# A change to a kernel

A Trainium2 kernel in raw Bass. Each change is traced through the code before it is run; then its result is given, and at the end why.

## The inputs

From the reference program:

~~~python
kernel_name = 'mk_audio_tower_d1_tok_audfeat256_r4_84e5c6'
~~~

The reference program's inputs, by name, type and shape:

~~~text
x: float32 [32, 256, 64]
L0_tok_w: float32 [64]
L0_tok_b: float32 [1]
L0_attn_Wq: float32 [64, 64]
L0_attn_bq: float32 [64]
L0_attn_Wk: float32 [64, 64]
L0_attn_bk: float32 [64]
L0_attn_Wv: float32 [64, 64]
L0_attn_bv: float32 [64]
L0_attn_Wo: float32 [64, 64]
L0_attn_bo: float32 [64]
L0_ffn_gamma: float32 [64]
L0_ffn_beta: float32 [64]
L0_ffn_Wr: float32 [64, 8]
L0_ffn_br: float32 [8]
L0_ffn_W1: float32 [8, 64, 128]
L0_ffn_b1: float32 [8, 128]
L0_ffn_W2: float32 [8, 128, 64]
L0_ffn_b2: float32 [8, 64]
~~~

## The kernel

This version passes the check below. Parts that the changes do not touch are left out, as marked.

~~~python
import concourse.bass as bass
from concourse import mybir
from concourse.alu_op_type import AluOpType as ALU
from contextlib import ExitStack
def audio_tower_kernel(
    nc: bass.Bass,
    x: bass.AP,
    tok_w: bass.AP,
    tok_b: bass.AP,
    Wq: bass.AP,
    bq: bass.AP,
    Wk: bass.AP,
# ... lines 13 to 26 left out
):
# ... lines 28 to 31 left out
    B, N, D = x.shape
    S = out.shape[1]
    P = 128
    T = N // P
    R = 2
    Q = S // R
    NE, HID = W1.shape[0], W1.shape[2]
    UB = 4
    UNITS = B // UB
    TU = UB * T
    C = 2 * S
    G = 4
    MB = 3
    VX = D + 2
    SCALE = float(D) ** -0.5
    EPS = 1e-5
    STAT = 6
    x_rows = x.rearrange("b (p t) d -> p b (t d)", t=T)
    out_rows = out.rearrange("b (p r) d -> p b (r d)", r=R)
    mixd = nc.dram_tensor("mixd", (UNITS, 2 * NE, C), fp32).ap()
    scored = nc.dram_tensor("scored", (UNITS, UB * N), fp32).ap()
    rdend = nc.dram_tensor("rdend", (UNITS, 2 * G, Q), fp32).ap()
    rstd2d = nc.dram_tensor("rstd2d", (UNITS, 2 * G, Q), fp32).ap()
    ctx = ExitStack()
    with ctx:
        def sb(name, shape, dt=fp32):
            return ctx.enter_context(nc.sbuf_tensor(name, shape, dt))
        def sem(name):
            return ctx.enter_context(nc.semaphore(name))
        ident = sb("ident", [P, P])
# ... lines 62 to 67 stand in the diff
        falling = sb("falling", [Q, NE])
        tok_col = sb("tok_col", [D, 2])
        wb_bc = sb("wb_bc", [P, D + 1])
        w_bc, b_col = wb_bc[:, 0:D], wb_bc[:, D:D + 1]
        bo_col = sb("bo_col", [P, 1])
# ... lines 73 to 88 left out
        gamma_col = sb("gamma_col", [P, 1])
        beta_col = sb("beta_col", [D, 1])
        wr_raw = sb("wr_raw", [P, NE])
        wr_bd = sb("wr_bd", [P, 2, NE])
        br_bc = sb("br_bc", [Q, NE])
# ... lines 94 to 99 stand in the diff
        w2_sb = sb("w2_sb", [HID, NE, D])
        b2_nat = sb("b2_nat", [NE, 2 * D])
        b2_col = sb("b2_col", [P, NE])
        X = sb("X", [P, B, T * D])
        xw = [sb(f"xw{i}", [P, TU, D]) for i in range(2)]
# ... lines 105 to 119 left out
        XZ = [sb(f"XZ{i}", [P, TU, D]) for i in range(2)]
# ... lines 121 to 123 left out
        pick = [sb(f"pick{i}", [P, TU, S]) for i in range(2)]
        H = sb("H", [P, UNITS, C])
        zT = [sb(f"zT{i}", [P, C]) for i in range(2)]
        qT = sb("qT", [P, 2, S])
        kT = sb("kT", [P, 2, S])
        v = [sb(f"v{i}", [Q, 2, R, 2, VX]) for i in range(2)]
        nmax = [sb(f"nmax{i}", [Q, 2 * R]) for i in range(2)]
        E = [sb(f"E{i}", [Q, 2, R, S]) for i in range(2)]
        den = [sb(f"den{i}", [Q, 2, 2, R]) for i in range(2)]
        rden = sb("rden", [Q, 2 * G])
        rden_q = sb("rden_q", [Q, 2 * G])
        rden_qk = sb("rden_qk", [Q, 2 * G])
        rdenT = sb("rdenT", [2 * G, Q])
        rdbc = sb("rdbc", [P, C])
        ET = [sb(f"ET{i}", [Q, 2, R * S]) for i in range(2)]
        OT = sb("OT", [P, C])
        attn = sb("attn", [P, C])
        sq2 = sb("sq2", [P, C])
        veps2 = sb("veps2", [Q, 2 * G])
        rstd2 = sb("rstd2", [Q, 2 * G])
        rstd2T = sb("rstd2T", [2 * G, Q])
        rbc2 = sb("rbc2", [P, C])
        uT = sb("uT", [P, UNITS, C])
        lg = sb("lg", [Q, 2 * G, NE])
        is1 = sb("is1", [Q, 2 * G, NE])
        pr1 = sb("pr1", [Q, 2 * G, NE])
        top2 = sb("top2", [Q, 2 * G])
        is2 = sb("is2", [Q, 2 * G, NE])
        pr2 = sb("pr2", [Q, 2 * G, NE])
        sel2 = sb("sel2", [Q, 2 * G, NE])
        gap = sb("gap", [Q, 2 * G])
        tanh = sb("tanh", [Q, 2 * G])
        lean = sb("lean", [Q, 2 * G, NE])
        mix = sb("mix", [Q, 2 * G, NE])
        mT = sb("mT", [2 * NE, C])
        mb = [sb(f"mb{i}", [P, NE, C]) for i in range(MB)]
        hid = [sb(f"hid{i}", [HID, 2, C]) for i in range(4)]
        ye = [sb(f"ye{i}", [P, C]) for i in range(4)]
        acc = [sb(f"acc{i}", [P, C]) for i in range(4)]
        warm = sb("warm", [HID, 1])
        y = [sb(f"y{i}", [Q, 2, 2, R, D]) for i in range(4)]
        PD = [ctx.enter_context(nc.psum_tensor(f"PD{i}", [P, 2, 512], fp32)) for i in range(4)]
        z_ps = hT_ps = OT_ps = PD[0][:, 0, 0:C]
        tie_ps = PD[0][:, 1, 0:3 * P]
        rank_ps = [PD[0][:, 1, 3 * P + TU * i:3 * P + TU * (i + 1)] for i in range(2)]
# ... lines 169 to 179 stand in the diff
        back_ps = PD[3][0:Q, 1, :]
        last_ps = [PD[3][0:Q, 1, 0:2 * P], PD[2][0:Q, 0, 0:2 * P]]
        line0_ps = PD[1][:, :, :]
        wb_ps = PD[2][:, 1, 0:D + 1]
        def scratch(i):
            return PD[0][0:Q, 1, i * 64:(i + 1) * 64].rearrange("p (g e) -> p g e", e=NE)
        lg_ps, sel1_s, lg2_s, both_s, diff_s = (scratch(i) for i in range(5))
        top1_s, pm1_s, pm2_s = (PD[0][0:Q, 1, 320 + 8 * i:328 + 8 * i] for i in range(3))
        fall_s = PD[0][0:Q, 1, C:C + NE]
        wqT_ps, wkT_ps, woT_ps = PD[3][:, 0, 0:D], PD[3][:, 0, D:2 * D], PD[3][0:D, 0, 2 * D:3 * D]
# ... lines 190 to 197 stand in the diff
        pool_prep, pe_prep, act_prep, dve_prep = sem("pool_prep"), sem("pe_prep"), sem("act_prep"), sem("dve_prep")
        xw0_ok, line0_ok = sem("xw0_ok"), sem("line0_ok")
        xw_ok, sc_ok, scoreTp_ok, scoreT_ok, scored_ok = (
            sem("xw_ok"), sem("sc_ok"), sem("scoreTp_ok"), sem("scoreT_ok"), sem("scored_ok"))
        expneg_ok, gate_ok, xg_ok, cmp_ok, pick_ok = sem("expneg_ok"), sem("gate_ok"), sem("xg_ok"), sem("cmp_ok"), sem("pick_ok")
        srow_in = [sem(f"srow_in{i}") for i in range(2)]
        hTp_ok, hT_ok = sem("hTp_ok"), sem("hT_ok")
        stat_ok, spread_ok, inv_ok, xz_ok, zp_ok, z_ok = (
            sem("stat_ok"), sem("spread_ok"), sem("inv_ok"), sem("xz_ok"), sem("zp_ok"), sem("z_ok"))
        SPREAD = 8
        qkp_ok, vp_ok, q_ok, k_ok, v_ok = sem("qkp_ok"), sem("vp_ok"), sem("q_ok"), sem("k_ok"), sem("v_ok")
        S_ok, max_ok, exp_ok, ETp_ok, ET_ok, OTp_ok, OT_ok = (
            sem("S_ok"), sem("max_ok"), sem("exp_ok"), sem("ETp_ok"), sem("ET_ok"), sem("OTp_ok"), sem("OT_ok"))
        rd_step, rdenTp_ok, rdenT_ok, rdend_ok, rd_in, attn_ok, h1_ok = (
            sem("rd_step"), sem("rdenTp_ok"), sem("rdenT_ok"), sem("rdend_ok"), sem("rd_in"), sem("attn_ok"), sem("h1_ok"))
        c2p_ok, sq2_ok, var2p_ok, veps2_ok, rstd2_ok = sem("c2p_ok"), sem("sq2_ok"), sem("var2p_ok"), sem("veps2_ok"), sem("rstd2_ok")
        rstd2Tp_ok, rstd2T_ok, rstd2d_ok, rb2_in, u_ok = (
            sem("rstd2Tp_ok"), sem("rstd2T_ok"), sem("rstd2d_ok"), sem("rb2_in"), sem("u_ok"))
        lgp_ok, top, tanh_ok, mTp_ok, mT_ok, mixd_ok = (
            sem("lgp_ok"), sem("top"), sem("tanh_ok"), sem("mTp_ok"), sem("mT_ok"), sem("mixd_ok"))
        mb_in = [[sem(f"mb_in{i}_{h}") for h in range(2)] for i in range(MB)]
        TOP = 17
        hidp_ok, hid_ok, yp_ok, ye_ok, acc_ok = sem("hidp_ok"), sem("hid_ok"), sem("yp_ok"), sem("ye_ok"), sem("acc_ok")
        backp_ok, y_ok = sem("backp_ok"), sem("y_ok")
        stored = [sem(f"stored{i}") for i in range(4)]
        last_ok, last_y_ok = [sem(f"last_ok{i}") for i in range(2)], sem("last_y_ok")
# ... lines 224 to 229 left out
        def cols(pr, qt=0, n=1):
            c0 = pr * S + qt * Q
            return slice(c0, c0 + n * Q)
        halves = [slice(p * D, (p + 1) * D) for p in range(2)]
# ... lines 234 to 238 left out
        def read_mix(queue, n, half):
# ... lines 240 to 243 left out
            for i, p in enumerate(halves):
# ... lines 245 to 248 left out
        def _(sp):
# ... lines 250 to 252 left out
            for p in halves:
# ... lines 254 to 258 left out
            def write_scores(u):
                sp.wait_ge(scoreT_ok, u)
# ... lines 261 to 267 left out
            def spread(dst, line, done):
                for i, p in enumerate(halves):
                    sp.dma_start(dst[p, :], line[i * G:(i + 1) * G, :].rearrange("g q -> (g q)").partition_broadcast(D))\
                        .then_inc(done, 16)
            def write_den(u):
                sp.wait_ge(rdenT_ok, u + 1)
# ... lines 274 to 279 left out
            def write_std2(u):
                sp.wait_ge(rstd2T_ok, u + 1)
                sp.dma_start(rstd2d[u], rstd2T[:, :]).then_inc(rstd2d_ok, 16)
            def read_std2(u):
                sp.wait_ge(rstd2d_ok, 16 * (u + 1))
                if u >= 1:
                    sp.wait_ge(u_ok, u)
                spread(rbc2, rstd2d[u], rb2_in)
# ... lines 288 to 294 left out
            for p in halves:
# ... lines 296 to 300 left out
            for p in halves:
                sp.dma_start(wr_raw[p, :], Wr).then_inc(ffn_in, 16)
# ... lines 303 to 305 left out
            for p in halves:
                sp.dma_start(w1_raw[p, :, :], W1.rearrange("e d h -> d e h")).then_inc(w1_in, 16)
            for p in halves:
                sp.dma_start(gamma_col[p, :], gamma.unsqueeze(1)).then_inc(late_in, 16)
# ... lines 310 to 349 left out
            for pr, done in enumerate((y_ok, last_y_ok)):
# ... lines 351 to 357 left out
        def _(pool):
# ... lines 359 to 365 left out
            pool.iota(row_no[:, :], pattern=[[1, R], [R, Q]], base=0, channel_multiplier=0,
                      allow_small_or_imprecise_dtypes=True).then_inc(pool_prep, 1)
            pool.affine_select(out=ident[:, :], in_=ident[:, :], compare_op=ALU.not_equal, fill=1.0,
# ... lines 369 to 372 left out
            def weigh(u):
# ... lines 374 to 376 left out
                pool.tensor_tensor(xw[u % 2][:, :, :], X[:, tile(u), :].rearrange("p b (t d) -> p (b t) d", d=D),
                                   w_bc[:, None, :].to_broadcast([P, TU, D]), ALU.mult).then_inc(xw_ok, 1)
            def apply_gate(u):
# ... lines 380 to 384 left out
                pool.tensor_tensor(x_u, x_u, gate[u % 2][:, :, None].to_broadcast([P, TU, D]), ALU.mult).then_inc(xg_ok, 1)
            def inverse_std(u):
# ... lines 387 to 389 left out
                pool.tensor_tensor(inner[:, :], st[:, :, 2], st[:, :, 5], ALU.add).then_inc(spread_ok, 1)
                pool.wait_ge(spread_ok, done + 1)
                pool.tensor_tensor(apart2[:, :], apart[:, :], apart[:, :], ALU.mult).then_inc(spread_ok, 1)
                pool.wait_ge(gate_ok, 2 * u + 1)
                pool.tensor_tensor(plus2[:, :], one_plus[u % 2][:, :], one_plus[u % 2][:, :], ALU.mult).then_inc(spread_ok, 1)
                pool.wait_ge(spread_ok, done + 4)
                pool.tensor_scalar(eps_g[:, :], plus2[:, :], 4.0 * EPS, 1e30, ALU.mult, ALU.min).then_inc(spread_ok, 1)
                pool.wait_ge(spread_ok, done + 5)
                pool.tensor_tensor(outer[:, :], apart2[:, :], eps_g[:, :], ALU.add).then_inc(spread_ok, 1)
                pool.wait_ge(spread_ok, done + 6)
                pool.tensor_scalar(outer16[:, :], outer[:, :], 16.0, None, ALU.mult).then_inc(spread_ok, 1)
                pool.wait_ge(spread_ok, done + 7)
                pool.tensor_tensor(spread64[:, :], outer16[:, :], inner[:, :], ALU.add).then_inc(spread_ok, 1)
# ... lines 403 to 406 left out
            def normalise(u):
# ... lines 408 to 411 left out
                pool.tensor_tensor(XZ[u % 2][:, :, :], x_u, inv[:, :, None].to_broadcast([P, TU, D]), ALU.mult).then_inc(xz_ok, 1)
            def inverse_std2(u):
                pool.wait_ge(veps2_ok, u + 1)
                if u >= 1:
                    pool.wait_ge(rstd2Tp_ok, u)
                pool.tensor_tensor(rstd2[:, :], veps2[:, :], neg_half[0:Q, :], ALU.pow).then_inc(rstd2_ok, 1)
            def scale_out(u):
                pool.wait_ge(OT_ok, u + 1)
                pool.wait_ge(rd_in, 32 * (u + 1))
                if u >= 1:
                    pool.wait_ge(h1_ok, u)
                pool.tensor_tensor(attn[:, :], OT[:, :], rdbc[:, :], ALU.mult).then_inc(attn_ok, 1)
            def residual(u):
                pool.wait_ge(attn_ok, u + 1)
                pool.wait_ge(hT_ok, u + 1)
                pool.tensor_tensor(H[:, u, :], H[:, u, :], attn[:, :], ALU.add).then_inc(h1_ok, 1)
            def gather(k):
                n, e = divmod(k, NE)
                pool.wait_ge(ye_ok, k + 1)
                if e == 0:
                    pool.wait_ge(h1_ok, n + 1)
# ... lines 433 to 436 left out
                pool.tensor_tensor(acc[n % 4][:, :], H[:, n, :] if e == 0 else acc[n % 4][:, :], ye[k % 4][:, :], ALU.add)\
# ... lines 438 to 466 left out
            for i in range(4):
# ... lines 468 to 472 left out
                pool.tensor_tensor(acc[3][:, S:C], acc[3][:, S:C], ye[i][:, S:C], ALU.add).then_inc(last_ok[1], 1)
        @block.scalar
        def _(act):
# ... lines 476 to 480 left out
            def centre_weights():
                act.wait_ge(w_in, 48)
                for i, w in enumerate((wq_nat, wk_nat, wv_nat)):
                    if i >= 1:
                        act.wait_ge(flat_ok, i)
                    act.activation(flat[:, :], w[:, 0, :], ACT.Copy, scale=-1.0 / D,
                                   accum_out=neg_mean[:, i:i + 1]).then_inc(flat_ok, 1)
                for i, w in enumerate((wq_nat, wk_nat, wv_nat)):
                    act.wait_ge(flat_ok, i + 1)
                    act.activation(w_cen[i][:, :, :], w[:, :, :], ACT.Identity, bias=neg_mean[:, i:i + 1]).then_inc(cen_ok, 1)
            def prepare_attn():
                act.wait_ge(pe_prep, 1)
                act.wait_ge(dve_prep, 2)
                act.activation(woT[:, :], woT_ps, ACT.Copy).then_inc(act_prep, 1)
                for i, p in enumerate(halves):
                    act.activation(wq_bd[p, p], wqT_ps[p, :], ACT.Copy)
                    act.activation(wk_bd[p, p], wkT_ps[p, :], ACT.Copy)
                    act.activation(wv_bd[p, i, D:D + 1], wqT_ps[p, 0:1], ACT.Copy)
                    act.activation(wv_bd[p, i, D + 1:VX], wkT_ps[p, 0:1], ACT.Copy)
                act.wait_ge(pe_prep, 2)
                for i, p in enumerate(halves):
                    act.activation(wv_bd[p, i, 0:D], wv_ps[p, :], ACT.Copy)
                act.activation(vbias[:, 0:D], bv_ps, ACT.Copy).then_inc(act_prep, 1)
                act.activation(bq_col[:, :], bq_raw[:, :], ACT.Copy, scale=SCALE).then_inc(act_prep, 1)
# ... lines 505 to 511 stand in the diff
                    act.wait_ge(gate_ok, 2 * u)
                act.activation(expneg[:, :], score[u % 3][:, :], ACT.Exp, scale=-1.0).then_inc(expneg_ok, 1)
            def copy_scoreT(u):
                act.wait_ge(scoreTp_ok, u)
                if u >= 2:
                    act.wait_ge(scored_ok, 16 * (u - 1))
                act.activation(scoreT[:, :], scoreT_ps, ACT.Copy).then_inc(scoreT_ok, 1)
            def copy_denT(u):
                act.wait_ge(rdenTp_ok, u + 1)
                if u >= 1:
                    act.wait_ge(rdend_ok, 16 * u)
                act.activation(rdenT[:, :], rdenT_ps[u], ACT.Copy).then_inc(rdenT_ok, 1)
            def copy_std2T(u):
# ... lines 525 to 531 stand in the diff
                    act.wait_ge(bo_in, 32)
                act.activation(H[:, u, :], hT_ps, ACT.Identity, bias=bo_col[:, 0:1]).then_inc(hT_ok, 1)
            def copy_z(u):
                act.wait_ge(zp_ok, u + 1)
                if u >= 2:
                    act.wait_ge(vp_ok, u - 1)
                act.activation(zT[u % 2][:, :], z_ps, ACT.Copy, scale=float(D) ** 0.5).then_inc(z_ok, 1)
            def copy_q(u):
# ... lines 540 to 542 left out
                act.activation(qT[:, :, :], qk_ps[:, :, 0:S], ACT.Identity, bias=bq_col[:, 0:1], scale=SCALE).then_inc(q_ok, 1)
            def copy_k(u):
                act.activation(kT[:, :, :], qk_ps[:, :, S:2 * S], ACT.Identity, bias=bk_col[:, 0:1]).then_inc(k_ok, 1)
            def softmax(u, pr, ps=range(2)):
# ... lines 547 to 550 left out
                for p in ps:
                    act.wait_ge(max_ok, 4 * u + 2 * pr + p + 1)
                    for qt in range(R):
                        last = act.activation(E[pr][:, p, qt, :], S_ps[pr][:, p, qt * S:(qt + 1) * S], ACT.Exp,
                                              bias=nmax[pr][:, p * R + qt:p * R + qt + 1], scale=1.0,
                                              accum_out=den[u % 2][:, p, pr, qt:qt + 1])
                    if p == 1:
                        last.then_inc(exp_ok, 1)
            def copy_ET(u, pr):
# ... lines 560 to 562 left out
                act.activation(ET[pr][:, :, :], ET_ps, ACT.Copy).then_inc(ET_ok, 1)
            def copy_OT(u):
# ... lines 565 to 567 left out
                if u >= 1:
                    act.wait_ge(attn_ok, u)
                act.activation(OT[:, :], OT_ps, ACT.Copy).then_inc(OT_ok, 1)
            def squares2(u):
# ... lines 572 to 578 stand in the diff
            def copy_mT(n):
                act.wait_ge(mTp_ok, n + 1)
                if n >= 1:
                    act.wait_ge(mixd_ok, 16 * n)
                act.activation(mT[:, :], mT_ps, ACT.Copy, scale=0.5).then_inc(mT_ok, 1)
            def gelu(k):
# ... lines 585 to 588 left out
                act.activation(hid[k % 4][:, :, :], hid_ps[k % 2][:, :, 0:C], ACT.Gelu,
                               bias=b1_eff[:, e:e + 1]).then_inc(hid_ok, 1)
            def copy_y(n):
# ... lines 592 to 594 left out
                for pr in range(2):
                    last = act.activation(y[n % 4][:, pr, :, :, :].rearrange("q p r d -> q r p d"),
                                          back_ps.rearrange("q (a r p d) -> q a r p d", a=2, r=R, p=2)[:, pr],
                                          ACT.Copy)
                last.then_inc(y_ok, 1)
            def copy_last_y():
                act.wait_ge(backp_ok, UNITS)
                act.wait_ge(stored[3], 16 * (UNITS // 4 - 1))
                act.activation(y[3][:, 0, :, :, :].rearrange("q p r d -> q r p d"),
                               last_ps[0].rearrange("q (r p d) -> q r p d", r=R, p=2), ACT.Copy).then_inc(y_ok, 1)
# ... lines 605 to 610 left out
            for s in range(UNITS):
                if (u := unit(s, 1)) is not None:
                    copy_ET(u, 0)
                copy_z(s)
                if (u := unit(s, -2)) is not None:
                    copy_scoreT(u)
                if (u := unit(s, 3)) is not None:
# ... lines 618 to 623 stand in the diff
                    exp_neg(u)
                if (u := unit(s, -4)) is not None:
                    load_x(act, u)
                if (u := unit(s, 1)) is not None:
                    copy_denT(u)
# ... lines 629 to 683 left out
        def _(pe):
            def prepare_attn():
                pe.wait_ge(attn_in, 16 * N_ATTN)
                pe.wait_ge(cen_ok, 3)
                pe.transpose(wqT_ps, w_cen[0][:, :, :].rearrange("o c d -> o (c d)"), ident[0:D, 0:D])
                pe.transpose(wkT_ps, w_cen[1][:, :, :].rearrange("o c d -> o (c d)"), ident[0:D, 0:D])
                pe.transpose(woT_ps, wo_nat[:, :], ident[0:D, 0:D]).then_inc(pe_prep, 1)
                pe.wait_ge(act_prep, 1)
                pe.matmul(wv_ps, w_cen[2][:, :, :].rearrange("o c d -> o (c d)"), woT[:, :], start=True, stop=True)
                pe.matmul(bv_ps, bv_col[:, 0:1].to_broadcast([D, Q]), woT[:, :], start=True, stop=True)\
                    .then_inc(pe_prep, 1)
            def expert_bias(e0, e1):
                pe.wait_ge(rdenT_ok, 1)
                pe.wait_ge(ffn_in, 16 * N_FFN)
                pe.wait_ge(w1_in, 16 * N_W1)
                for e in range(e0, e1):
                    pe.matmul(w1b_ps[:, e:e + 1], w1_raw[0:D, e, :], beta_col[:, :], start=True, stop=True)
            def prepare_ffn():
# ... lines 702 to 707 stand in the diff
                    last = pe.transpose(line0_ps[:, g // 4, (g % 4) * P:(g % 4 + 1) * P],
                                        score[0][:, g:g + 1].to_broadcast([P, P]), ident[:, :])
                    if g % 4 == 3:
                        last.then_inc(line0_ok, 1)
            def turn_score(u):
                pe.wait_ge(sc_ok, 2 * u + 2)
                if u >= 2:
                    pe.wait_ge(scoreT_ok, u - 1)
                if u >= 3:
                    pe.wait_ge(exp_ok, 2 * (u - 2))
                pe.transpose(scoreT_ps, score[u % 3][:, :], ident[:, :]).then_inc(scoreTp_ok, 1)
            def select_z(u, pr):
# ... lines 720 to 725 left out
                for t in range(T):
                    for p in range(2):
                        g = (2 * pr + p) * T + t
                        last = pe.matmul(z_ps[halves[p], cols(pr, 0, R)], XZ[u % 2][:, g, :], pick[u % 2][:, g, :],
                                         start=(t == 0), stop=(t == T - 1))
                if pr == 1:
                    last.then_inc(zp_ok, 1)
            def select(u, pr):
                pe.wait_ge(xg_ok, u + 1)
                pe.wait_ge(z_ok, u + 1)
                for t in range(T):
                    for p in range(2):
                        b = 2 * pr + p
                        last = pe.matmul(hT_ps[halves[p], cols(pr, 0, R)], X[:, u * UB + b, t * D:(t + 1) * D],
                                         pick[u % 2][:, b * T + t, :], start=(t == 0), stop=(t == T - 1))
                if pr == 1:
# ... lines 742 to 753 stand in the diff
                    pe.wait_ge(act_prep, 3)
                else:
                    pe.wait_ge(ET_ok, 2 * u)
                for i, w in enumerate((wq_bd, wk_bd)):
                    for pr in range(2):
                        for p in range(2):
                            last = pe.matmul(qk_ps[halves[p ^ pr], pr, i * S:(i + 1) * S], w[halves[p], halves[p]],
                                             zT[u % 2][halves[p], cols(pr, 0, R)], start=True, stop=True)
                last.then_inc(qkp_ok, 1)
            def values(u):
                pe.wait_ge(scoreT_ok, min(u + 2, UNITS - 1))
                if u >= 1:
                    pe.wait_ge(exp_ok, 2 * u)
                for pr in range(2):
                    for qt in range(R):
                        last = pe.matmul(v_ps[:, pr, qt * 2 * VX:(qt + 1) * 2 * VX], zT[u % 2][:, cols(pr, qt)],
                                         wv_bd[:, :, :].rearrange("p a c -> p (a c)"), start=True, stop=True)
                last.then_inc(vp_ok, 1)
            def scores(u, pr):
# ... lines 773 to 776 left out
                for qt in range(R):
                    for p in range(2):
                        last = pe.matmul(S_ps[pr][:, p, qt * S:(qt + 1) * S], qT[halves[p ^ pr], pr, qt * Q:(qt + 1) * Q],
                                         kT[halves[p ^ pr], pr, :], start=True, stop=True)
                last.then_inc(S_ok, 1)
            def turn_exp(u, pr):
                pe.wait_ge(exp_ok, 2 * u + pr + 1)
# ... lines 784 to 786 left out
                for p in range(2):
                    for kt in range(R):
                        for qt in range(R):
                            last = pe.transpose(ET_ps[:, p, kt * S + qt * Q:kt * S + (qt + 1) * Q],
                                                E[pr][:, p, qt, kt * Q:(kt + 1) * Q], ident[0:Q, 0:Q])
                last.then_inc(ETp_ok, 1)
            def attend(u, pr):
# ... lines 794 to 799 left out
                for kt in range(R):
                    for p in range(2):
                        last = pe.matmul(OT_ps[halves[p], cols(pr, 0, R)], v[u % 2][:, pr, kt, p, 0:D],
                                         ET[pr][:, p, kt * S:(kt + 1) * S], start=(kt == 0), stop=(kt == R - 1))
                last.then_inc(OTp_ok, 1)
            def centre2(u):
# ... lines 806 to 820 stand in the diff
                pe.wait_ge(u_ok, n + 1)
                if n == 0:
                    pe.wait_ge(dve_prep, 8)
                else:
                    pe.wait_ge(mT_ok, n)
                for g in range(G):
                    last = pe.matmul(lg_ps[:, 2 * g:2 * g + 2, :], uT[:, n, g * Q:(g + 1) * Q],
                                     wr_bd[:, :, :].rearrange("p a e -> p (a e)"), start=True, stop=True)
                last.then_inc(lgp_ok, 1)
            def turn_mix(n):
                pe.wait_ge(top, TOP * (n + 1))
                for g in range(G):
                    last = pe.transpose(mT_ps[:, g * Q:(g + 1) * Q],
                                        mix[:, 2 * g:2 * g + 2, :].rearrange("q a e -> q (a e)"), ident[0:Q, 0:Q])
                last.then_inc(mTp_ok, 1)
            def hidden(k):
                n, e = divmod(k, NE)
                if k == 0:
                    pe.wait_ge(act_prep, 4)
                    pe.wait_ge(w2_in, 16)
                    pe.wait_ge(exp_ok, 2 * UNITS)
                if k == 1:
                    pe.wait_ge(ET_ok, 2 * UNITS)
                if k >= 2:
                    pe.wait_ge(hid_ok, k - 1)
# ... lines 846 to 859 stand in the diff
                if k >= 2:
                    pe.wait_ge(ye_ok, k - 1)
                for p in range(2):
                    last = pe.matmul(y_ps[k % 2][halves[p], :], w2_sb[:, e, :], hid[k % 4][:, p, :], start=True, stop=True)
                last.then_inc(yp_ok, 1)
# ... lines 865 to 871 stand in the diff
                    last = pe.transpose(back_ps[:, g * P:(g + 1) * P], acc[n % 4][:, g * Q:(g + 1) * Q], ident[:, :])
                last.then_inc(backp_ok, 1)
            pe.wait_ge(pool_prep, 4)
            pe.wait_ge(tok_in, 32)
            pe.transpose(wb_ps[:, 0:D], tok_col[:, 0:1].to_broadcast([D, P]), ident[0:D, 0:D])
            pe.transpose(wb_ps[:, D:D + 1], tok_col[0:1, 1:2].to_broadcast([1, P]), ident[0:1, 0:1]).then_inc(wbp_ok, 1)
# ... lines 878 to 880 left out
            for s in range(UNITS):
# ... lines 882 to 884 left out
                select_z(s, 1)
                if (u := unit(s, -2)) is not None:
                    turn_score(u)
                if (u := unit(s, 3)) is not None:
# ... lines 889 to 894 stand in the diff
                if (u := unit(s, 1)) is not None:
                    turn_den(u)
                project(s)
                if (u := unit(s, 2)) is not None:
# ... lines 899 to 913 left out
                if s == 1:
                    expert_bias(4, 6)
                if (u := unit(s, 1)) is not None and s < UNITS - 1:
                    attend(u, 1)
# ... lines 918 to 923 stand in the diff
                    attend(s - 1, 1)
                turn_exp(s, 0)
            hidden(0)
            turn_exp(UNITS - 1, 1)
# ... lines 928 to 963 left out
            for pr in range(2):
                pe.wait_ge(last_ok[pr], 4)
                for r in range(R):
                    last = pe.transpose(last_ps[pr][:, r * P:(r + 1) * P], acc[3][:, cols(pr, r)], ident[:, :])
                last.then_inc(backp_ok, 1)
        @block.vector
        def _(dve):
            dve.memset(tie[:, :, :], -2e-38)
# ... lines 972 to 977 stand in the diff
            dve.memset(wr_bd[:, :, :], 0.0)
            dve.memset(neg_half[:, :], -0.5).then_inc(dve_prep, 1)
            def weigh0():
                dve.wait_ge(x_in[0], 32)
                dve.wait_ge(wb_ok, 1)
                dve.tensor_tensor(xw[0][:, :, :], X[:, tile(0), :].rearrange("p b (t d) -> p (b t) d", d=D),
                                  w_bc[:, None, :].to_broadcast([P, TU, D]), ALU.mult).then_inc(xw0_ok, 1)
            def score_sum(u):
# ... lines 986 to 990 left out
                dve.tensor_reduce(ssum[:, :], xw[u % 2][:, :, :], AX.X, ALU.add).then_inc(sc_ok, 1)
# ... lines 992 to 997 left out
                dve.tensor_tensor(score[u % 3][:, :], ssum[:, :], b_col.to_broadcast([P, TU]), ALU.add).then_inc(sc_ok, 1)
            def gate_value(u):
                dve.wait_ge(expneg_ok, u + 1)
                if u >= 2:
                    dve.wait_ge(spread_ok, SPREAD * (u - 1))
                dve.tensor_scalar(one_plus[u % 2][:, :], expneg[:, :], 1.0, None, ALU.add).then_inc(gate_ok, 1)
                dve.wait_ge(gate_ok, 2 * u + 1)
                if u >= 2:
                    dve.wait_ge(xg_ok, u - 1)
                dve.reciprocal(gate[u % 2][:, :], one_plus[u % 2][:, :]).then_inc(gate_ok, 1)
# ... lines 1008 to 1022 left out
            def one_hot(u, prs=(0, 1)):
# ... lines 1024 to 1027 left out
                dve.tensor_tensor(pick[u % 2][:, gs, :], row_no[:, None, :].to_broadcast([P, n, S]),
                                  rank_ps[u % 2][:, gs, None].to_broadcast([P, n, S]), ALU.is_equal)\
                    .then_inc(pick_ok, len(prs))
            def statistics(u):
# ... lines 1032 to 1034 left out
                for g in range(TU):
                    b, t = divmod(g, T)
                    last = dve.bn_stats(stat[u % 2][:, g, :], X[:, u * UB + b, t * D:(t + 1) * D])
                last.then_inc(stat_ok, 1)
            def copy_v(u):
# ... lines 1040 to 1043 left out
                for pr in range(2):
                    dve.tensor_tensor(v[u % 2][:, pr, :, :, :].rearrange("q r p c -> q (r p) c"),
                                      v_ps[:, pr, :].rearrange("q (g c) -> q g c", c=VX),
                                      vbias[:, None, :].to_broadcast([Q, 2 * R, VX]), ALU.add).then_inc(v_ok, 1)
            def row_max(u, pr):
                dve.wait_ge(S_ok, 2 * u + pr + 1)
                if u >= 1:
                    dve.wait_ge(exp_ok, 2 * (u - 1) + pr + 1)
                for p in range(2):
                    dve.tensor_reduce(nmax[pr][:, p * R:(p + 1) * R], S_ps[pr][:, p, :].rearrange("q (r s) -> q r s", r=R),
                                      AX.X, ALU.max, negate=True).then_inc(max_ok, 1)
            def one_over_den(u):
                vu = v[u % 2][:, :, :, :, :].rearrange("q a r p c -> q p (a r) c")
                by_p = [a[:, :].rearrange("q (p g) -> q p g", g=G) for a in (rden, rden_q, rden_qk)]
                dve.wait_ge(exp_ok, 2 * (u + 1))
# ... lines 1059 to 1061 left out
                dve.scalar_tensor_tensor(out=by_p[1], in0=vu[:, :, :, D], scalar=0.0, in1=by_p[0],
                                         op0=ALU.not_equal, op1=ALU.mult).then_inc(rd_step, 1)
                dve.wait_ge(rd_step, 3 * u + 2)
                if u >= 1:
                    dve.wait_ge(rdenTp_ok, u)
                dve.scalar_tensor_tensor(out=by_p[2], in0=vu[:, :, :, D + 1], scalar=0.0, in1=by_p[1],
                                         op0=ALU.not_equal, op1=ALU.mult).then_inc(rd_step, 1)
            def var_eps2(u):
# ... lines 1070 to 1086 stand in the diff
                dve.wait_ge(dve_prep, 6)
                dve.tensor_tensor(br_eff[:, :], wrb_ps, br_bc[:, :], ALU.add)
                dve.tensor_tensor(b1_eff[:, :], w1b_ps, b1_T[:, :], ALU.add).then_inc(dve_prep, 1)
            def copy_ET0(u):
                dve.wait_ge(ETp_ok, 2 * u + 1)
                dve.wait_ge(OTp_ok, 2 * (u - 1) + 1)
                dve.tensor_copy(ET[0][:, :, :], ET_ps).then_inc(ET_ok, 1)
            def bc(a):
                return a[:, :, None].to_broadcast([Q, 2 * G, NE])
            def route(n, part):
                done = TOP * n
                if part == 0:
                    dve.wait_ge(lgp_ok, n + 1)
                    dve.tensor_tensor(lg[:, :, :], lg_ps, br_eff[:, None, :].to_broadcast([Q, 2 * G, NE]), ALU.add)\
# ... lines 1101 to 1106 left out
                    dve.tensor_tensor(pr1[:, :, :], is1[:, :, :], fall_s[:, None, :].to_broadcast([Q, 2 * G, NE]), ALU.mult)\
                        .then_inc(top, 1)
                if part == 1:
# ... lines 1110 to 1114 left out
                    dve.scalar_tensor_tensor(out=lg2_s, in0=sel1_s, scalar=-3e38, in1=lg[:, :, :],
                                             op0=ALU.mult, op1=ALU.add).then_inc(top, 1)
                    dve.wait_ge(top, done + 7)
                    dve.tensor_reduce(top2[:, :], lg2_s, AX.X, ALU.max).then_inc(top, 1)
                if part == 2:
# ... lines 1120 to 1123 left out
                    dve.tensor_tensor(pr2[:, :, :], is2[:, :, :], fall_s[:, None, :].to_broadcast([Q, 2 * G, NE]), ALU.mult)\
# ... lines 1125 to 1129 left out
                if part == 3:
                    dve.wait_ge(top, done + 13)
                    dve.tensor_tensor(both_s, sel1_s, sel2[:, :, :], ALU.add).then_inc(top, 1)
# ... lines 1133 to 1135 left out
                    dve.tensor_tensor(lean[:, :, :], diff_s, bc(tanh[:, :]), ALU.mult).then_inc(top, 1)
# ... lines 1137 to 1139 left out
                    dve.tensor_tensor(mix[:, :, :], both_s, lean[:, :, :], ALU.add).then_inc(top, 1)
            def weighted(k):
# ... lines 1142 to 1147 left out
                dve.scalar_tensor_tensor(out=ye[k % 4][:, :], in0=y_ps[k % 2], scalar=b2_col[:, e:e + 1],
                                         in1=mb[n % MB][:, e, :], op0=ALU.add, op1=ALU.mult).then_inc(ye_ok, 1)
            dve.wait_ge(pool_prep, 2)
            dve.tensor_copy(tie_ps, tie[:, :, :].rearrange("p a b -> p (a b)")).then_inc(dve_prep, 1)
            dve.wait_ge(dve_prep, 2)
# ... lines 1153 to 1158 stand in the diff
            dve.tensor_tensor(center[:, :], ident[:, :], block_mean[:, :], ALU.subtract).then_inc(dve_prep, 1)
            dve.wait_ge(wbp_ok, 1)
            dve.tensor_copy(wb_bc[:, :], wb_ps).then_inc(wb_ok, 1)
# ... lines 1162 to 1169 stand in the diff
            score_sum(2)
            gate_value(1)
            statistics(1)
# ... lines 1173 to 1179 stand in the diff
                    one_over_den(u)
                if (u := unit(s, -1)) is not None:
                    compare(u, 0)
                    compare(u, 1)
                    one_hot(u)
# ... lines 1185 to 1196 left out
                row_max(s, 1)
                if (u := unit(s, -3)) is not None:
                    score_sum(u)
                if (u := unit(s, 2)) is not None:
                    var_eps2(u)
# ... lines 1202 to 1207 stand in the diff
            route(1, 1)
            route(1, 2)
            route(1, 3)
            for k in range(K):
# ... lines 1212 to 1225 left out
                if k >= K - 4:
# ... lines 1227 to 1232 left out
                    dve.tensor_tensor(acc[3][:, 0:S], acc[3][:, 0:S], ye[i][:, 0:S], ALU.add).then_inc(last_ok[0], 1)
            dve.wait_ge(backp_ok, UNITS + 1)
            dve.wait_ge(stored[3], 16 * (UNITS // 4 - 1))
            dve.tensor_copy(y[3][:, 1, :, :, :].rearrange("q p r d -> q r p d"),
                            last_ps[1].rearrange("q (r p d) -> q r p d", r=R, p=2)).then_inc(last_y_ok, 1)
# ... lines 1238 to 1257 left out
~~~

## The check

Each version is built for the chip and then run in the instruction-level simulator with its race detector on. The run must end, and the outputs must be finite and agree with the reference within bounds. A version can fail by a data race, a semaphore race, a deadlock, NaN or inf, wrong values, a read of memory that it has not written, or a refusal by the build. The simulator fills memory that was never written with NaN and refuses most reads of bytes that still belong to an earlier tile.

## Change 1, to the kernel above

~~~diff
--- before.py
+++ after.py
@@ -62,6 +62,7 @@
         block_mean = sb("block_mean", [P, P])
         center = sb("center", [P, P])
         ones2 = sb("ones2", [P, 2])
+        ones2_x = sb("ones2_x", [P, 2])
         tie = sb("tie", [P, 3, P])
         row_no = sb("row_no", [P, S])
         neg_half = sb("neg_half", [P, TU])
@@ -94,6 +95,8 @@
         br_eff = sb("br_eff", [Q, NE])
         w1_raw = sb("w1_raw", [P, NE, HID])
         w1_g = sb("w1_g", [P, NE, HID])
+        w1_c = w1_raw
+        wr_g = sb("wr_g", [P, NE])
         b1_nat = sb("b1_nat", [NE, HID])
         b1_T = sb("b1_T", [HID, NE])
         b1_eff = sb("b1_eff", [HID, NE])
@@ -169,11 +172,10 @@
         qk_ps, ET_ps = PD[1][:, :, 0:2 * S], PD[1][0:Q, :, 0:R * S]
         S_ps, v_ps = [PD[1 + i][0:Q, :, 0:R * S] for i in range(2)], PD[2][0:Q, :, 0:2 * R * VX]
         scoreT_ps = PD[2][0:TU, 0, 0:P]
-        bank2 = [u % 2 if u < UNITS - 2 else 1 for u in range(UNITS)]
-        c2_ps = [PD[3][:, b, 0:C] for b in bank2]
-        var2_ps = [PD[3][0:Q, b, C:C + 2 * G] for b in bank2]
-        rstd2T_ps = [PD[3][0:2 * G, b, C:C + Q] for b in bank2]
-        rdenT_ps = [PD[3][0:2 * G, (u + 1) % 2, C:C + Q] for u in range(UNITS - 1)] + [PD[0][0:2 * G, 0, C:C + Q]]
+        quad = [u < UNITS - 2 for u in range(UNITS)]
+        c2_ps = [PD[3][:, :, 0:S] if quad[u] else PD[3][:, 1, 0:C].rearrange("p (a c) -> p a c", a=2) for u in range(UNITS)]
+        var2_ps, rstd2T_ps = PD[3][0:Q, 1, C:C + 2 * G], PD[3][0:2 * G, 1, C:C + Q]
+        rdenT_ps = [PD[3 if u < UNITS - 1 else 0][0:2 * G, 0, C:C + Q] for u in range(UNITS)]
         hid_ps = [PD[2], PD[1]]
         y_ps = [PD[3][:, 0, 0:C], PD[0][:, 0, 0:C]]
         mT_ps = PD[0][0:2 * NE, 1, 0:C]
@@ -190,8 +192,10 @@
         wv_ps, bv_ps = PD[3][:, 1, 0:D], PD[3][0:Q, 1, D:2 * D]
         w1b_ps, b1_ps, b2_ps, wrb_ps = (PD[3][:, 1, 2 * D + NE * i:2 * D + NE * (i + 1)] for i in range(4))
         wrb_ps = wrb_ps[0:Q]
+        wrc_ps, w1c_ps = PD[3][:, 1, 2 * D + 4 * NE:2 * D + 5 * NE], PD[2][:, :, :]
         x_in = [sem(f"x_in{i}") for i in range(UNITS)]
         tok_in, wbp_ok, wb_ok, w2_in = sem("tok_in"), sem("wbp_ok"), sem("wb_ok"), sem("w2_in")
+        w1g_ok, w1cp_ok, w1c_ok, wrg_ok, wr_ok = sem("w1g_ok"), sem("w1cp_ok"), sem("w1c_ok"), sem("wrg_ok"), sem("wr_ok")
         attn_in, ffn_in, w1_in, late_in = sem("attn_in"), sem("ffn_in"), sem("w1_in"), sem("late_in")
         w_in, bo_in, flat_ok, cen_ok = sem("w_in"), sem("bo_in"), sem("flat_ok"), sem("cen_ok")
         N_ATTN, N_FFN, N_W1, N_LATE = 8, 6, 2, 3
@@ -505,7 +509,12 @@
             def prepare_ffn():
                 act.wait_ge(w1_in, 16 * N_W1)
                 act.wait_ge(late_in, 16 * N_LATE)
-                act.activation(w1_g[:, :, :], w1_raw[:, :, :], ACT.Identity, scale=gamma_col[:, 0:1]).then_inc(act_prep, 1)
+                act.activation(w1_g[:, :, :], w1_raw[:, :, :], ACT.Identity, scale=gamma_col[:, 0:1]).then_inc(w1g_ok, 1)
+            def copy_centred():
+                act.wait_ge(w1cp_ok, 1)
+                act.wait_ge(pe_prep, 3)
+                act.activation(w1_c[:, :, :].rearrange("p e h -> p (e h)"), w1c_ps.rearrange("p b c -> p (b c)"), ACT.Copy)\
+                    .then_inc(act_prep, 1)
             def exp_neg(u):
                 act.wait_ge(sc_ok, 2 * u + 2)
                 if u >= 1:
@@ -525,7 +534,7 @@
                 act.wait_ge(rstd2Tp_ok, u + 1)
                 if u >= 1:
                     act.wait_ge(rstd2d_ok, 16 * u)
-                act.activation(rstd2T[:, :], rstd2T_ps[u], ACT.Copy).then_inc(rstd2T_ok, 1)
+                act.activation(rstd2T[:, :], rstd2T_ps, ACT.Copy).then_inc(rstd2T_ok, 1)
             def copy_hT(u):
                 act.wait_ge(hTp_ok, u + 1)
                 if u == 0:
@@ -572,7 +581,7 @@
                 act.wait_ge(c2p_ok, u + 1)
                 if u >= 1:
                     act.wait_ge(var2p_ok, u)
-                act.activation(sq2[:, :], c2_ps[u], ACT.Square, scale=((1.0 + EPS) / D) ** 0.5).then_inc(sq2_ok, 1)
+                act.activation(sq2[:, :].rearrange("p (a c) -> p a c", a=2), c2_ps[u], ACT.Square, scale=((1.0 + EPS) / D) ** 0.5).then_inc(sq2_ok, 1)
             def gap_tanh(n):
                 act.wait_ge(top, TOP * n + 13)
                 act.activation(tanh[:, :], gap[:, :], ACT.Tanh, scale=0.5).then_inc(tanh_ok, 1)
@@ -618,6 +627,8 @@
                     copy_std2T(u)
                 if (u := unit(s, 1)) is not None:
                     copy_ET(u, 1)
+                if s == 2:
+                    copy_centred()
                 if s >= 1:
                     copy_hT(s)
                 if (u := unit(s, -2)) is not None:
@@ -702,6 +713,21 @@
                 pe.matmul(wrb_ps, beta_col[:, 0:1].to_broadcast([D, Q]), wr_raw[0:D, :], start=True, stop=True)
                 pe.transpose(b1_ps, b1_nat[:, :], ident[0:NE, 0:NE])
                 pe.transpose(b2_ps, b2_nat[:, :], ident[0:NE, 0:NE]).then_inc(pe_prep, 1)
+            def centre_experts():
+                pe.wait_ge(w1g_ok, 1)
+                pe.wait_ge(exp_ok, 4)
+                pe.wait_ge(scoreT_ok, 4)
+                rows = w1_g[:, :, :].rearrange("p e h -> p (e h)")
+                for bank in range(2):
+                    for i, p in enumerate(halves):
+                        last = pe.matmul(w1c_ps[halves[i ^ bank], bank, :], center[p, p],
+                                         rows[p, bank * 512:(bank + 1) * 512], start=True, stop=True)
+                last.then_inc(w1cp_ok, 1)
+            def centre_router():
+                pe.wait_ge(wrg_ok, 1)
+                for p in halves:
+                    last = pe.matmul(wrc_ps[p, :], center[p, p], wr_g[p, :], start=True, stop=True)
+                last.then_inc(pe_prep, 1)
             def spread_score0():
                 pe.wait_ge(sc_ok, 2)
                 for g in range(TU):
@@ -742,12 +768,10 @@
                     last.then_inc(hTp_ok, 1)
             def turn_den(u):
                 pe.wait_ge(rd_step, 3 * (u + 1))
-                if 3 <= u < UNITS - 1:
-                    pe.wait_ge(u_ok, u - 2)
                 pe.transpose(rdenT_ps[u], rden_qk[:, :], ident[0:Q, 0:Q]).then_inc(rdenTp_ok, 1)
             def turn_std2(u):
                 pe.wait_ge(rstd2_ok, u + 1)
-                pe.transpose(rstd2T_ps[u], rstd2[:, :], ident[0:Q, 0:Q]).then_inc(rstd2Tp_ok, 1)
+                pe.transpose(rstd2T_ps, rstd2[:, :], ident[0:Q, 0:Q]).then_inc(rstd2Tp_ok, 1)
             def project(u):
                 pe.wait_ge(z_ok, u + 1)
                 if u == 0:
@@ -806,15 +830,23 @@
                 pe.wait_ge(h1_ok, u + 1)
                 if u <= 1:
                     pe.wait_ge(dve_prep, 7)
+                    pe.wait_ge(wr_ok, 1)
                 else:
-                    pe.wait_ge(u_ok, u - 1 if u < UNITS - 2 else u)
-                if u + 1 < UNITS - 1:
-                    pe.wait_ge(rdenT_ok, u + 2)
-                pe.matmul(c2_ps[u], center[:, :], H[:, u, :], start=True, stop=True).then_inc(c2p_ok, 1)
+                    pe.wait_ge(rstd2T_ok, u - 1 if quad[u] else u)
+                if not quad[u]:
+                    pe.matmul(c2_ps[u].rearrange("p a c -> p (a c)"), center[:, :], H[:, u, :], start=True, stop=True).then_inc(c2p_ok, 1)
+                    return
+                pe.wait_ge(rdenT_ok, u + 2)
+                for pr in range(2):
+                    for p in range(2):
+                        last = pe.matmul(c2_ps[u][halves[p ^ pr], pr, :], center[halves[p], halves[p]],
+                                         H[halves[p], u, cols(pr, 0, R)], start=True, stop=True)
+                last.then_inc(c2p_ok, 1)
             def variance2(u):
                 pe.wait_ge(sq2_ok, u + 1)
                 for g in range(G):
-                    last = pe.matmul(var2_ps[u].rearrange("q (p g) -> q p g", g=G)[:, :, g], sq2[:, g * Q:(g + 1) * Q], ones2[:, :],
+                    last = pe.matmul(var2_ps.rearrange("q (p g) -> q p g", g=G)[:, :, g], sq2[:, g * Q:(g + 1) * Q],
+                                     (ones2_x if quad[u] and g >= R else ones2)[:, :],
                                      start=True, stop=True)
                 last.then_inc(var2p_ok, 1)
             def logits(n):
@@ -846,14 +878,14 @@
                 if k % NE == 0:
                     pe.wait_ge(u_ok, n + 1)
                 for p in range(2):
-                    last = pe.matmul(hid_ps[k % 2][:, p, 0:C], w1_g[halves[p], e, :], uT[halves[p], n, :],
+                    last = pe.matmul(hid_ps[k % 2][:, p, 0:C], w1_c[halves[p], e, :], uT[halves[p], n, :],
                                      start=True, stop=True)
                 last.then_inc(hidp_ok, 1)
             def second(k):
                 e = k % NE
                 pe.wait_ge(hid_ok, k + 1)
                 if k == 0:
-                    pe.wait_ge(u_ok, UNITS - 3)
+                    pe.wait_ge(rstd2T_ok, UNITS - 3)
                 if k == 1:
                     pe.wait_ge(OT_ok, UNITS)
                     pe.wait_ge(rdenT_ok, UNITS)
@@ -865,7 +897,7 @@
             def turn_back(n):
                 pe.wait_ge(acc_ok, NE * (n + 1))
                 if n == 0:
-                    pe.wait_ge(u_ok, UNITS)
+                    pe.wait_ge(rstd2T_ok, UNITS)
                 else:
                     pe.wait_ge(y_ok, n)
                 for g in range(G):
@@ -889,6 +921,8 @@
                     turn_std2(u)
                 if (u := unit(s, 1)) is not None:
                     turn_exp(u, 1)
+                if s == 2:
+                    centre_experts()
                 if s >= 1:
                     select(s, 0)
                     select(s, 1)
@@ -918,6 +952,7 @@
                 if s == 1:
                     expert_bias(6, NE)
                     prepare_ffn()
+                    centre_router()
                 if (u := unit(s, 2)) is not None:
                     variance2(u)
                 if s == UNITS - 1:
@@ -972,6 +1007,7 @@
             dve.memset(ident[:, :], 0.0).then_inc(dve_prep, 1)
             dve.memset(block_mean[:, :], 0.0)
             dve.memset(ones2[:, :], 0.0)
+            dve.memset(ones2_x[:, :], 0.0)
             dve.memset(wq_bd[:, :], 0.0)
             dve.memset(wk_bd[:, :], 0.0)
             dve.memset(wv_bd[:, :, :], 0.0)
@@ -1070,17 +1106,21 @@
                 dve.wait_ge(var2p_ok, u + 1)
                 if u >= 1:
                     dve.wait_ge(rstd2_ok, u)
-                dve.tensor_scalar(veps2[:, :], var2_ps[u], EPS * EPS, None, ALU.add).then_inc(veps2_ok, 1)
+                dve.tensor_scalar(veps2[:, :], var2_ps, EPS * EPS, None, ALU.add).then_inc(veps2_ok, 1)
             def normalise2(u):
                 dve.wait_ge(rb2_in, 32 * (u + 1))
-                dve.tensor_tensor(uT[:, u, :], c2_ps[u], rbc2[:, :], ALU.mult).then_inc(u_ok, 1)
+                dve.wait_ge(h1_ok, u + 1)
+                dve.tensor_tensor(uT[:, u, :], H[:, u, :], rbc2[:, :], ALU.mult).then_inc(u_ok, 1)
             def prepare_router():
                 dve.wait_ge(ffn_in, 16 * N_FFN)
                 dve.wait_ge(late_in, 16 * N_LATE)
+                dve.tensor_scalar(wr_g[:, :], wr_raw[:, :], gamma_col[:, 0:1], None, ALU.mult).then_inc(wrg_ok, 1)
+            def copy_router():
                 for i, p in enumerate(halves):
-                    dve.tensor_scalar(wr_bd[p, i, :], wr_raw[p, :], gamma_col[p, 0:1], None, ALU.mult)
+                    last = dve.tensor_copy(wr_bd[p, i, :], wrc_ps[p, :])
+                last.then_inc(wr_ok, 1)
             def prepare_ffn():
-                dve.wait_ge(pe_prep, 3)
+                dve.wait_ge(pe_prep, 4)
                 dve.wait_ge(late_in, 16 * N_LATE)
                 dve.tensor_copy(b1_T[:, :], b1_ps).then_inc(dve_prep, 1)
                 dve.tensor_copy(b2_col[:, :], b2_ps)
@@ -1153,6 +1193,8 @@
             dve.memset(block_mean[halves[0], halves[0]], 1.0 / D)
             dve.memset(block_mean[halves[1], halves[1]], 1.0 / D)
             dve.memset(ones2[halves[0], 0:1], 1.0)
+            dve.memset(ones2_x[halves[0], 1:2], 1.0)
+            dve.memset(ones2_x[halves[1], 0:1], 1.0)
             dve.memset(ones2[halves[1], 1:2], 1.0).then_inc(dve_prep, 1)
             dve.wait_ge(pool_prep, 4)
             dve.wait_ge(dve_prep, 4)
@@ -1162,8 +1204,8 @@
             weigh0()
             score_sum(0)
             statistics(0)
+            gate_value(0)
             score_sum(1)
-            gate_value(0)
             for pr in range(2):
                 compare(0, pr)
                 one_hot(0, [pr])
@@ -1173,7 +1215,7 @@
             for s in range(UNITS):
                 if s == 2:
                     prepare_ffn()
-                    prepare_router()
+                    copy_router()
                 if s == UNITS - 1:
                     route(0, 0)
                 if (u := unit(s, 1)) is not None:
@@ -1202,6 +1244,8 @@
                 if (u := unit(s, -2)) is not None:
                     gate_value(u)
                     statistics(u)
+                if s == 1:
+                    prepare_router()
             copy_ET0(UNITS - 1)
             route(1, 0)
             one_over_den(UNITS - 1)
~~~

### Trace

**Step 1. Hunks.**
- New SBUF `ones2_x` (8 B per partition) and `wr_g`; `w1_c` is an alias of `w1_raw`.
- PSUM: `c2_ps` spans both banks of PD[3] (columns 0:S each) for u < UNITS-2, and bank 1 0:C otherwise. `var2_ps`/`rstd2T_ps` are fixed in bank 1, `rdenT_ps` in bank 0 (last unit in PD[0]). New `wrc_ps` (PD[3] bank 1) and `w1c_ps` (all of PD[2]). Five semaphores.
- ACT: `prepare_ffn` increments `w1g_ok`; `copy_centred` at s==2 increments `act_prep`; `squares2` writes a 3-D view; `copy_std2T` uses the single view.
- PE: `centre_experts` (s==2), `centre_router` (s==1), `turn_den` loses its wait, `centre2` gets new waits and quadrant matmuls, `variance2` uses `ones2_x`, `hidden` reads `w1_c`, and `second` and `turn_back` wait on `rstd2T_ok`.
- DVE: memsets, `normalise2` reads H, router split in two, `pe_prep` 4, and the order of `gate_value(0)` and `score_sum(1)` swapped.

**Step 2. Shapes.** `line0_ps` holds 8 transposes of 128, which gives TU = 8. `scratch` of 64 = 8·NE gives NE = 8. `halves` over 128 partitions give D = 64. `w1c_ps` has 1024 columns, so HID = 128. The scratch ends at column 344, below `fall_s` at C, which fits S = 204, Q = 102, C = 408. So `var2_ps` is 408:416, `rstd2T_ps` and `rdenT_ps` are 408:510, and `wrc_ps` is 160:168. All stay within 512.

**Step 3. Is the algebra right?** `center` is symmetric and block diagonal, so (center·h)·w = h·(center·w). `uT` is now H·rstd, and both readers, `logits` and `hidden`, use centred weights. `w1b_ps` and `wrb_ps` still use raw weights with beta, as they must. In `centre_experts`, bank 1 sends half i to `halves[i ^ 1]`. Both halves of `w1_raw` and `gamma_col` are loaded from the same source, so the swap changes no value.

**Step 4. Variance layout.** For pr = 1, `c2_ps[u][halves[p ^ pr], pr, :]` exchanges halves. `sq2` columns 204:408 are g = 2, 3, and `g >= R` selects `ones2_x`, where half 0 feeds column 1 and half 1 column 0. That undoes the exchange. For units that are not quad, `ones2` stays. The zero memset of `ones2_x` precedes the ones on DVE with `dve.wait_ge(dve_prep, 2)` between, and the counted memset follows it.

**Step 5. `w1_raw` overwritten in place.** Earlier readers are `expert_bias` on PE and ACT's scaling. `copy_centred` waits `pe_prep` 3, which follows `expert_bias(6, NE)` and PE's `prepare_ffn`; matmuls complete in program order. ACT's read is covered by `w1g_ok` → `w1cp_ok`. `hidden(0)` waits `act_prep` 4: 3 from `prepare_attn`, the fourth now from `copy_centred`.

**Step 6. PD[2] at s = 2.** Before `centre_experts`, PD[2] held v(1), scores(1,1) and scoreT(4). `exp_ok` 4 covers softmax of unit 1, which follows the row maxima and hence the value copy. `turn_score(4)` raises `scoreTp_ok` to 4, since numbering starts at unit 1, and `scoreT_ok` 4 covers its copy. ACT performs `copy_scoreT(4)` before `copy_centred`, so no cycle arises there.
Who holds back the next write, `values(2)`, until ACT has read `w1c_ps`? Its own waits, `scoreT_ok` 4 and `exp_ok` 4, do not. But `project(2)` is followed by the unit(s, 2) block, where `centre2(0)` belongs, since `variance2` is printed later. It waits `rdenT_ok` 2. ACT issues `copy_denT(1)` after `copy_centred`, and ScalarE is strict FIFO according to the Trainium skill's TensorE page. The call to `values` is unprinted; lying after that block, it is ordered.

**Step 7. Bank 0 of PD[3].** The alternation of `rdenT_ps` is gone. `turn_den(1)` overwrites `rdenT_ps(0)`: `expert_bias` at s = 1 waits `rdenT_ok` 1. `turn_den(2)` at s = 3 follows `centre2(0)`, which waited for 2. In general `centre2(s-2)` waits `rdenT_ok` s. Against ACT reading c2 in bank 0, `variance2(s-3)` waited `sq2_ok` in the previous step, so the removed `u_ok` wait is not needed: DVE no longer reads c2.

**Step 8. Bank 1 of PD[3].** `centre2(u)` at s = u+2 waits only `rstd2T_ok` u-1, which leaves out unit u-1, whose transpose was issued earlier in the same step. Can its ACT read collide with the new write? ACT runs `copy_std2T(s-3)` before `copy_denT(s-1)`, and `rdenT_ok` u+2 covers the latter. For u = 5 that is `rdenT_ok` 7, for u = 1 it is 3. Units that are not quad wait `rstd2T_ok` u directly. DVE's read of var2 precedes `rstd2_ok`, which `turn_std2` waits for. PSUM needs guarding by bank × quadrant, per the skill's PSUM page, and these waits order whole-bank users.

**Step 9. Router.** At s = 1 PE stops in `centre_router` until DVE reaches the end of s = 1. DVE needs scores(1,1), issued earlier by PE, and `gate_value(3)`, fed by ACT's `exp_neg(3)`. `attend(0, 1)` also precedes the block, so Pool's attention output is not starved. Nothing DVE needs is seen behind it (`turn_exp(1, 0)` serves s = 2). DVE's `prepare_ffn` then waits `pe_prep` 4 and `copy_router` reads written bytes. `centre2(0)` waits `dve_prep` 7 and `wr_ok` before overwriting that area, and later logits inherit the wait.

**Step 10. ACT's call of `prepare_ffn`.** Its place is left out. It must precede s = 2's `copy_centred`, or `w1g_ok` never arrives. No printed line contradicts an earlier place, but none proves it.

**Step 11. Tail.** `second(0)` writes bank 0; `variance2(UNITS-3)` and `rdenT_ok` UNITS-1 already cleared it. `turn_back(0)` waits `rstd2T_ok` UNITS, the last bank 1 read. `normalise2` waits `h1_ok`. `scoreT_ok` 4 needs UNITS ≥ 5; the old guard `3 <= u < UNITS - 1` suggests as much.

**Step 12. DVE swap.** `gate_value(0)` needs `exp_neg(0)`, which waits only `sc_ok` 2, given by `score_sum(0)`. No dependence on `score_sum(1)` is printed.

**Step 13. Legality.** K = M = 64 tiles at partitions 0/64 mirror `project`. The ACT output is fp32 and PSUM reads are by ACT or DVE only. The merge of (b c) is contiguous. Growth of SBUF is about 40 B.

**Step 14. Weighing.** No fault was found. The riskiest access is ACT's read of `w1c_ps` against `values(2)`, closed by `pe.wait_ge(rdenT_ok, u + 2)`. The remaining doubt is the unprinted call order on ACT and PE. The forecast is a pass.

Verdict before the run: it passes the check (chance of passing: 80 in 100).

### Result

The version passed the check. It also gave the right result on a Trainium2 chip.

## Why change 1 passed

A near version failed with a data race:

~~~text
PsumBankConflict: PSUM bank conflict (core 0): PE WRITE(PD3) and the earlier PE WRITE(PD3) both use PSUM bank 6, partitions 64-95, and nothing orders them: the earlier instruction is PE instruction #176 and engine PE is only synchronized with PE instructions through #166. PSUM collision: two Tensor Engine matmuls from different row tiles (stationary operands at SBUF partitions 64 and 0, tiling mode 64x64) write the same PSUM bank quadrant (partitions 64-127 and 64-127) without ordering. The PE array runs different row tiles of one tiling mode concurrently; on trn2 this is NRT error 1004 (PSUM_COLLISION) at 4 or more fp32 columns per matmul and silently wrong sums at 1-2 columns.
[cut]
~~~

From that version to this one (the hunks that bear on the fault; 5 others are left out):

~~~diff
--- before.py
+++ after.py
@@ -173,9 +173,8 @@
         S_ps, v_ps = [PD[1 + i][0:Q, :, 0:R * S] for i in range(2)], PD[2][0:Q, :, 0:2 * R * VX]
         scoreT_ps = PD[2][0:TU, 0, 0:P]
-        bank2 = [u % 2 if u < UNITS - 2 else 1 for u in range(UNITS)]
-        c2_ps = [PD[3][:, b, 0:C] for b in bank2]
-        var2_ps = [PD[3][0:Q, b, C:C + 2 * G] for b in bank2]
-        rstd2T_ps = [PD[3][0:2 * G, b, C:C + Q] for b in bank2]
-        rdenT_ps = [PD[3][0:2 * G, (u + 1) % 2, C:C + Q] for u in range(UNITS - 1)] + [PD[0][0:2 * G, 0, C:C + Q]]
+        quad = [u < UNITS - 2 for u in range(UNITS)]
+        c2_ps = [PD[3][:, :, 0:S] if quad[u] else PD[3][:, 1, 0:C].rearrange("p (a c) -> p a c", a=2) for u in range(UNITS)]
+        var2_ps, rstd2T_ps = PD[3][0:Q, 1, C:C + 2 * G], PD[3][0:2 * G, 1, C:C + Q]
+        rdenT_ps = [PD[3 if u < UNITS - 1 else 0][0:2 * G, 0, C:C + Q] for u in range(UNITS)]
         hid_ps = [PD[2], PD[1]]
         y_ps = [PD[3][:, 0, 0:C], PD[0][:, 0, 0:C]]
@@ -836,10 +833,12 @@
                     pe.wait_ge(wr_ok, 1)
                 else:
-                    pe.wait_ge(rstd2T_ok, u - 1 if u < UNITS - 2 else u)
-                if u + 1 < UNITS - 1:
-                    pe.wait_ge(rdenT_ok, u + 2)
+                    pe.wait_ge(rstd2T_ok, u - 1 if quad[u] else u)
+                if not quad[u]:
+                    pe.matmul(c2_ps[u].rearrange("p a c -> p (a c)"), center[:, :], H[:, u, :], start=True, stop=True).then_inc(c2p_ok, 1)
+                    return
+                pe.wait_ge(rdenT_ok, u + 2)
                 for pr in range(2):
                     for p in range(2):
-                        last = pe.matmul(c2_ps[u][halves[p ^ pr], cols(pr, 0, R)], center[halves[p], halves[p]],
+                        last = pe.matmul(c2_ps[u][halves[p ^ pr], pr, :], center[halves[p], halves[p]],
                                          H[halves[p], u, cols(pr, 0, R)], start=True, stop=True)
                 last.then_inc(c2p_ok, 1)
~~~

The riskiest place is the half-swapping matmul in `centre2`. For pr = 0, p = 1 the stationary operand `center[halves[p], halves[p]]` starts at partition 64 and the output at 64. For pr = 1, p = 0 they start at 0 and 64. These are two row tiles writing the same partitions, and no wait stands between them in the loop. `c2_ps[u][halves[p ^ pr], pr, :]` with `c2_ps = PD[3][:, :, 0:S]` keeps it right: pr picks the bank, so each bank and half receives one row tile.

The near version wrote `c2_ps[u][halves[p ^ pr], cols(pr, 0, R)]` inside a single bank. Its message names PD3, bank 6, stationary operands at partitions 64 and 0, and quadrants 64-127. The pair is likely pr = 0, p = 1 followed by pr = 1, p = 0. Disjoint columns did not help.

The rule is in the message and in the Trainium skill's PSUM page: different row tiles of one tiling mode may not write one bank and quadrant together. In-order completion of matmuls does not excuse it. `centre_experts` obeys the rule through `halves[i ^ bank], bank`. `centre_router` has one row tile per half. Units that are not quad use one full `center[:, :]` matmul.

The trace in hindsight. The forecast was right, but no step asked the row-tile question. Steps 3 and 4 followed the exchange of halves only for values. Step 8 cited bank × quadrant only for the users of bank 1. Step 13 came nearest: its tiles "mirror `project`" is true, yet it never says that pr selecting the bank is what separates the row tiles. Steps 6, 9 and 10 rested on left-out call order (`values`, `scores`, ACT's `prepare_ffn`), and S = 204 in step 2 was a fit. The pass settles that the checker finds the handover of `w1c_ps` to `values(2)` ordered and that `w1g_ok` arrives; the chip run gave the right result.

To carry over. When a change splits a block-diagonal matmul into 64-row tiles with crossed output halves, list for each PSUM bank and quadrant the start partitions of the stationary operands that write it; two different ones of one tiling mode with nothing ordering them collide, even at disjoint columns.
